# A change to a kernel

A Trainium2 kernel in raw Bass. Each change is traced through the code before it is run; then its result is given, and at the end why.

## The inputs

The reference program's inputs, by name, type and shape:

~~~text
x: float32 [16, 256, 256]
ctx_1024: float32 [16, 256, 256]
L0_attn_W_attn: float32 [256, 768]
L0_attn_b_attn: float32 [768]
L0_attn_W_proj: float32 [256, 256]
L0_attn_b_proj: float32 [256]
L0_xattn_Wq: float32 [256, 1024]
L0_xattn_bq: float32 [1024]
L0_xattn_Wk: float32 [256, 1024]
L0_xattn_bk: float32 [1024]
L0_xattn_Wv: float32 [256, 1024]
L0_xattn_bv: float32 [1024]
L0_xattn_Wo: float32 [1024, 256]
L0_xattn_bo: float32 [256]
L0_ffn_weight_q: int8 [256, 256]
L0_ffn_weight_scale: float32 [256]
L0_ffn_bias: float32 [256]
~~~

## The kernel

This version passes the check below.

~~~python
from contextlib import ExitStack
import numpy as np
import concourse.bass as bass
from concourse import mybir
NB, T, C = 16, 256, 256
P = 128
QT = T // P
KC = C // P
H = 16
D1 = C // H
D2 = 64
N2 = H * D2
SC = P + T
STEPS = 2 * H
SLOTS = 6
EPS = 1e-5
QEPS = 1e-6
ROUND = 12582912.0
BIG = 3.0e38
ROPE_BASE = 10000.0
Q_PARTS = (0, 0, 0, 1, 1, 2)
K_PARTS = (0, 1, 2, 0, 1, 0)
PRODUCTS = ((0, 0), (0, 1), (1, 0))
UNITS = [
    (0, "q0", -1), (1, "k0", -1), (2, "q1", -1), (3, "k1", -1), (7, "o2", -2), (8, "v0", -1),
    (9, "v1", -1), (10, "q2", -1), (11, "xT", 1), (12, "k2", -1), (13, "qq", 1), (14, "q3", -1),
    (15, "xqT", -2), (16, "kk", 1), (17, "ffn", -2), (18, "v2", -1), (19, "vv", 1), (20, "v3", -1),
    (21, "k3", -1), (22, "ctxT", 0), (23, "o1", 0), (29, "x1T", 0),
]
EARLY = ("k0", "v0", "k1", "v1", "k2", "v2", "k3", "v3")
EARLY_STEP = 24
MIDDLE_STEPS = (15, 19)
O2_STEPS = (4, 5, 6, 7)
LOOP_FROM, LOOP_TO = 3, NB - 1
OUT_USES = 2 + H // 2
def there(b):
    return not isinstance(b, int) or 0 <= b < NB
def head_of(i, t):
    if t < 0:
        i, t = i - 1, t + STEPS
    b = i if t < H else i - 1
    if not there(b):
        return None
    if isinstance(i, int) and i == 0:
        count = t
    elif isinstance(i, int) and i == NB:
        count = STEPS * NB - 2 * H + t
    else:
        count = STEPS * i + (t - H)
    return (1, b, t, count) if t < H else (2, b, t - H, count)
def out_use(i, t):
    if t < 0:
        i, t = i - 1, t + STEPS
    if t < H:
        use = t // 8 if isinstance(i, int) and i == 0 else OUT_USES * i + (t // 8 - 8)
        return use, t % 8 == 0, t % 8 == 7
    p = (t - H) // 2
    use = OUT_USES * NB - 8 + p if isinstance(i, int) and i == NB else OUT_USES * i + (p - 6)
    return use, t % 2 == 0, t % 2 == 1
def copy_slot(t):
    t %= STEPS
    return t % 6 if t < 24 else t % 4
def group_of(t):
    size = 4 if t % STEPS < H else 2
    return t - t % size, t - t % size + size
def slot_free(i, t):
    last = max(u for u in range(t - STEPS, t) if copy_slot(u) == copy_slot(t))
    head = head_of(i, group_of(last)[1] - 1)
    return head[3] + 1 if head else 0
def out_parity(t):
    t %= STEPS
    return (t // 8 if t < H else (t - H) // 2) % 2
def units_of(i):
    units = [(step, what, n % 2) for n, (step, what, off) in enumerate(UNITS)
             if there(i + off) and not (isinstance(i, int) and i + off == 0 and what in EARLY)]
    if isinstance(i, int) and i == 0:
        units += [(EARLY_STEP + n, what, (n + 1) % 2) for n, what in enumerate(EARLY)]
        units.sort(key=lambda u: u[0])
    return units
def uses_before(i, what):
    units = units_of(i)
    place = [u[1] for u in units].index(what)
    bank = units[place][2]
    before = [u for j in range(-1, i) for u in units_of(j)] + units[:place]
    return bank, sum(u[2] == bank for u in before)
def bank_use(i, what, back=0):
    if isinstance(i, int):
        body = i - back
        return uses_before(0 if body == 1 and what in EARLY else body, what)
    per_body = len(UNITS) // 2
    bank, first = uses_before(LOOP_FROM - back, what)
    assert uses_before(LOOP_FROM + 1 - back, what) == (bank, first + per_body)
    return bank, per_body * i + (first - per_body * LOOP_FROM)
def units_at(i, t):
    return [what for step, what, _ in units_of(i) if step == t]
def wait(engine, sem, value):
    if isinstance(value, int) and value <= 0:
        return
    engine.wait_ge(sem, value)
def build(nc, x, ctx_in, w_attn, bqk, bqk_swapped, bv1, w_proj, b_proj, wq, bq, wk, bk, wv, bv, wo, bo,
          wf, wf_scale, bf, ident_in, rel_in, mask_in, rope_in, rope_col_in, out):
    f32, f32r, bf16, i8 = mybir.dt.float32, mybir.dt.float32r, mybir.dt.bfloat16, mybir.dt.int8
    ACT = mybir.ActivationFunctionType
    ALU = mybir.AluOpType
    AX = mybir.AxisListType
    start = 2 ** (-2 ** (-(np.log2(H) - 3)))
    slopes = [float(np.float32(start * start ** h)) for h in range(H)]
    with ExitStack() as stack:
        def sb(name, shape, dt=f32):
            return stack.enter_context(nc.sbuf_tensor(name, shape, dt))
        def bank(name):
            return stack.enter_context(nc.psum_tensor(name, [P, 512], f32))
        def sem(name):
            return stack.enter_context(nc.semaphore(name))
        w1_hl = [sb(f"w1_{n}", [P, KC, 3 * C], f32r) for n in "hl"]
        wq_hl = [sb(f"wq_{n}", [P, KC, N2], f32r) for n in "hl"]
        wk_hl = [sb(f"wk_{n}", [P, KC, N2], f32r) for n in "hl"]
        wv_hl = [sb(f"wv_{n}", [P, KC, N2], f32r) for n in "hl"]
        rope_col = sb("rope_col", [P, 2, 4])
        bqk_c = sb("bqk_c", [P, 2, 4])
        bqk_t = sb("bqk_t", [P, 2, 4])
        bqk_r = sb("bqk_r", [P, 4])
        bv1_c = sb("bv1_c", [P, KC])
        wp = sb("wp", [P, KC, C])
        bp_b = sb("bp_b", [P, C])
        bq_c = sb("bq_c", [P, N2 // P])
        bk_c = sb("bk_c", [P, N2 // P])
        bv_c = sb("bv_c", [P, N2 // P])
        wo_s = sb("wo_s", [P, N2 // P, C])
        bo_b = sb("bo_b", [P, C])
        wf_w = sb("wf_w", [P, KC, C // 4], mybir.dt.int32)
        wfT = sb("wfT", [P, KC, C], bf16)
        ws_b = sb("ws_b", [P, C])
        bf_b = sb("bf_b", [P, C])
        ident = sb("ident", [P, P])
        ident_b = sb("ident_b", [P, P], bf16)
        mask1 = sb("mask1", [P, T])
        alibi = sb("alibi", [P, H, T])
        minus_half = sb("minus_half", [P, QT])
        x_in = sb("x_in", [P, QT, C])
        c_in = sb("c_in", [P, QT, C])
        xT_hl = [sb(f"xT_{n}", [P, KC, T], f32r) for n in "hl"]
        qk1 = sb("qk1", [P, 4, T])
        parts = sb("parts", [P, 2, 3, KC, T], bf16)
        q_st = sb("q_st", [SLOTS * D1, H, T], bf16)
        k_st = sb("k_st", [SLOTS * D1, H, T], bf16)
        v1 = sb("v1", [P, QT, H // 2, 64])
        resid1 = sb("resid1", [P, QT, C])
        y1T = sb("y1T", [P, KC, T])
        x1 = sb("x1", [P, QT, C])
        x1T_hl = [sb(f"x1T_{n}", [P, KC, T], f32r) for n in "hl"]
        cT_hl = [sb(f"cT_{n}", [P, KC, T], f32r) for n in "hl"]
        q2 = sb("q2", [P, H // 2, T])
        k2 = sb("k2", [P, H // 2, T])
        v2 = sb("v2", [P, QT, N2])
        y2T = sb("y2T", [P, H // 2, T])
        w1 = alibi[:, 0:6].rearrange("p (k n) t -> p k (n t)", k=KC)
        w1r = alibi[:, 6:10].rearrange("p (k n) t -> p k (n t)", k=KC)
        rope = alibi[:, 10:14].rearrange("p (k n) t -> p k (n t)", k=KC)
        rope_t = y2T[:, 0:4].rearrange("p (k n) t -> p k (n t)", k=KC)
        rel, mask2 = y2T[:, 4], y2T[:, 5]
        wq_raw, wk_raw = (a[:].rearrange("p (k n) t -> p k (n t)", k=KC) for a in (q2, k2))
        wv_raw = v2
        resid2 = sb("resid2", [P, QT, C])
        x2 = sb("x2", [P, QT, C])
        resid3 = x2
        xq = sb("xq", [P, QT, C], bf16)
        xqT = sb("xqT", [P, KC, T], bf16)
        y_out = sb("y_out", [P, QT, C])
        x_div = y_out
        amax = sb("amax", [P, QT])
        x_inv = sb("x_inv", [P, QT])
        x_scale = sb("x_scale", [P, QT])
        ln_t = sb("ln_t", [P, QT, C])
        ln_s = [sb(f"ln_s{n}", [P, QT, 6]) for n in range(3)]
        ln_mv = [sb(f"ln_mv{n}", [P, QT, 2]) for n in range(3)]
        ln_v = [sb(f"ln_v{n}", [P, QT]) for n in range(3)]
        ln_r = [sb(f"ln_r{n}", [P, QT]) for n in range(3)]
        masked = sb("masked", [P, 2, SC])
        neg_max = sb("neg_max", [P, 2, 2])
        probs = sb("probs", [P, 2, SC])
        probsT = sb("probsT", [P, 6, SC])
        sums = sb("sums", [P, 2, H, QT])
        recip_h = sb("recip_h", [P, 2, QT, 8])
        recip = sb("recip", [P, 2, QT, P])
        recipT = recip[:].rearrange("p o q d -> p o (q d)")
        wf_b = probs[:, 0, 0:KC * C // 2].bitcast(bf16).rearrange("p (k c) -> p k c", k=KC)
        parts_dram = nc.dram_tensor("parts_dram", (2, 3, KC, P, T), bf16, kind="Internal").ap()
        score_bank = [bank(f"score_bank{n}") for n in range(2)]
        probsT_bank = [bank(f"probsT_bank{n}") for n in range(2)]
        out_bank = [bank(f"out_bank{n}") for n in range(2)]
        proj_bank = [bank(f"proj_bank{n}") for n in range(2)]
        ident_loaded = sem("ident_loaded")
        loaded_first = sem("loaded_first")
        loaded_rest = sem("loaded_rest")
        tables_loaded = sem("tables_loaded")
        setup_pool = sem("setup_pool")
        setup_dve = sem("setup_dve")
        rotated = sem("rotated")
        wf_turned = sem("wf_turned")
        bias_products = sem("bias_products")
        setup_act = sem("setup_act")
        waited = sem("waited")
        x_loaded = sem("x_loaded")
        c_loaded = sem("c_loaded")
        parts_ready = sem("parts_ready")
        parts_stored = sem("parts_stored")
        stacks_loaded = sem("stacks_loaded")
        resid1_ready = sem("resid1_ready")
        resid2_ready = sem("resid2_ready")
        resid3_ready = sem("resid3_ready")
        scale_steps = sem("scale_steps")
        high_ready = sem("high_ready")
        xT_high = sem("xT_high")
        xq_steps = sem("xq_steps")
        acc_ready = sem("acc_ready")
        ln_steps = [sem(f"ln_steps{n}") for n in range(3)]
        ln_dev = [sem(f"ln_dev{n}") for n in range(3)]
        out_stored = sem("out_stored")
        scores_ready = sem("scores_ready")
        max_ready = sem("max_ready")
        probs_ready = sem("probs_ready")
        turned = sem("turned")
        turned_copied = sem("turned_copied")
        pv_done = sem("pv_done")
        recip_h_ready = sem("recip_h_ready")
        recip_ready = sem("recip_ready")
        out_full = sem("out_full")
        recipT_ready = sem("recipT_ready")
        out_taken = sem("out_taken")
        proj_full = [sem(f"proj_full{n}") for n in range(2)]
        proj_taken = [sem(f"proj_taken{n}") for n in range(2)]
        FIRST_LOADS, TABLE_LOADS, REST_LOADS = 5, 3, 14
        FIRST_SETUP = 7
        SETUP = FIRST_SETUP + 2 + H + 3 + 2
        STACK_LOADS = 2 * SLOTS
        PARTS = 6
        LN_VECTOR = 5
        block = stack.enter_context(nc.Block())
        def bodies(engine, body, after_first=lambda: None):
            body(-1)
            after_first()
            for i in range(LOOP_FROM):
                body(i)
            with engine.Fori(LOOP_FROM, LOOP_TO) as i:
                body(i)
            for i in range(LOOP_TO, NB + 2):
                body(i)
        def wait_alone(engine, sem, value):
            engine.wait_ge(sem, value)
            if not isinstance(value, int):
                engine.sem_inc(waited, 1)
        def wait_taken(engine, i, what, back=0):
            n, before = bank_use(i, what, back)
            wait_alone(engine, proj_taken[n], before + 1)
        def tiles(ap):
            return ap.rearrange("(t p) c -> p t c", p=P)
        @block.sync
        def _(sp):
            sp.dma_start(ident[:], ident_in).then_inc(ident_loaded, 16)
            sp.dma_start(x_in[:], tiles(x[0])).then_inc(x_loaded, 16)
            for loaded, loads in (
                (loaded_first, ((w1, tiles(w_attn)), (rope, rope_in.partition_broadcast(P)))),
                (tables_loaded, ((rel, rel_in), (mask2, mask_in[1]), (mask1[:], mask_in[0]))),
                (loaded_rest, (
                    (bq_c[:], bq), (bk_c[:], bk), (bv1_c[:], bv1), (bv_c[:], bv),
                    (bp_b[:], b_proj.partition_broadcast(P)), (bo_b[:], bo.partition_broadcast(P)),
                    (wf_w[:], tiles(wf)), (wk_raw, tiles(wk)), (wv_raw[:], tiles(wv)), (wq_raw, tiles(wq)),
                    (wp[:], tiles(w_proj)), (wo_s[:], tiles(wo)), (ws_b[:], wf_scale.partition_broadcast(P)),
                    (bf_b[:], bf.partition_broadcast(P)),
                )),
            ):
                for dst, src in loads:
                    sp.dma_start(dst, src).then_inc(loaded, 16)
            def body(i):
                if there(i + 1) and there(i):
                    wait_taken(sp, i, "xT", back=1)
                    sp.wait_ge(resid1_ready, i + 1)
                    sp.dma_start(x_in[:], tiles(x[i + 1])).then_inc(x_loaded, 16)
                if there(i):
                    if there(i - 1):
                        wait_taken(sp, i, "ctxT", back=1)
                    sp.dma_start(c_in[:], tiles(ctx_in[i])).then_inc(c_loaded, 16)
                if there(i + 1):
                    b = i + 1
                    for n, (st, order) in enumerate(((q_st, Q_PARTS), (k_st, K_PARTS))):
                        wait_alone(sp, parts_ready, PARTS * b + 3 * n + 3)
                        if there(i):
                            wait_alone(sp, stacks_loaded, 16 * SLOTS * (2 * b - 1 + n))
                        sp.dma_start(parts_dram[n].rearrange("l c p t -> p (l c) t"),
                                     parts[:, n].rearrange("p l c t -> p (l c) t")).then_inc(parts_stored, 16)
                        wait_alone(sp, parts_stored, 32 * b + 16 * n + 16)
                        if there(i):
                            sp.wait_ge(scores_ready, head_of(i, H - 1)[3] + 1)
                        for s in range(SLOTS):
                            sp.dma_start(
                                st[s * D1:(s + 1) * D1],
                                parts_dram[n, order[s]].rearrange("c (h d) t -> d (c h) t", d=D1),
                            ).then_inc(stacks_loaded, 16)
                if there(i - 2):
                    sp.wait_ge(ln_steps[2], LN_VECTOR * (i - 2) + LN_VECTOR)
                    sp.dma_start(tiles(out[i - 2]), y_out[:]).then_inc(out_stored, 16)
            bodies(sp, body)
            sp.wait_ge(out_stored, 16 * NB + 16)
            sp.wait_ge(parts_stored, 32 * NB)
        @block.gpsimd
        def _(pool):
            pool.sem_inc(out_stored, 16)
            nc.gpsimd.memset(minus_half[:], -0.5)
            nc.gpsimd.memset(v1[:], 0.0).then_inc(setup_pool, 1)
            pool.wait_ge(setup_pool, 1)
            def deviation(n, b):
                wait_alone(pool, ln_steps[n], LN_VECTOR * b + 3)
                nc.gpsimd.tensor_scalar(ln_v[n][:], ln_mv[n][:, :, 1], EPS, None, ALU.add).then_inc(ln_dev[n], 1)
                pool.wait_ge(ln_dev[n], 2 * b + 1)
                nc.gpsimd.tensor_tensor(ln_r[n][:], ln_v[n][:], minus_half[:], ALU.pow).then_inc(ln_dev[n], 1)
            def body(i):
                if there(i - 2):
                    b = i - 2
                    deviation(1, b)
                    pool.wait_ge(xq_steps, 4 * b + 2)
                    nc.gpsimd.tensor_tensor(resid3[:], x2[:], bf_b[:].unsqueeze(1).to_broadcast([P, QT, C]),
                                            ALU.add).then_inc(resid3_ready, 1)
                if there(i - 1):
                    b = i - 1
                    pool.wait_ge(ln_steps[0], LN_VECTOR * b + 5)
                    wait(pool, ln_steps[1], LN_VECTOR * (b - 1) + 1 if there(b - 1) else 0)
                    nc.gpsimd.tensor_tensor(resid2[:], x1[:], bo_b[:].unsqueeze(1).to_broadcast([P, QT, C]),
                                            ALU.add).then_inc(resid2_ready, 1)
                if there(i + 1):
                    b = i + 1
                    for n, what in enumerate(("qq", "kk")):
                        cs = slice(KC * n, KC * n + KC)
                        wait_taken(pool, i, what)
                        nc.gpsimd.tensor_tensor(qk1[:, cs], qk1[:, cs], parts[:, n, 0], ALU.subtract
                                                ).then_inc(parts_ready, 1)
                        pool.wait_ge(parts_ready, PARTS * b + 3 * n + 2)
                        nc.gpsimd.tensor_tensor(parts[:, n, 2], qk1[:, cs], parts[:, n, 1], ALU.subtract
                                                ).then_inc(parts_ready, 1)
                if there(i - 2):
                    deviation(2, i - 2)
                if there(i):
                    deviation(0, i)
                if there(i + 1):
                    b = i + 1
                    if there(i):
                        pool.wait_ge(ln_steps[0], LN_VECTOR * i + 1)
                    else:
                        pool.wait_ge(setup_dve, SETUP)
                    pool.wait_ge(x_loaded, 16 * b + 16)
                    nc.gpsimd.tensor_tensor(resid1[:], x_in[:], bp_b[:].unsqueeze(1).to_broadcast([P, QT, C]),
                                            ALU.add).then_inc(resid1_ready, 1)
            bodies(pool, body, lambda: pool.wait_ge(loaded_rest, 16 * REST_LOADS))
        @block.scalar
        def _(act):
            for dst, src in ((rope_col[:], rope_col_in), (bqk_c[:, 0], bqk), (bqk_c[:, 1], bqk_swapped)):
                act.dma_start(dst, src).then_inc(loaded_first, 16)
            act.wait_ge(loaded_first, 16 * FIRST_LOADS)
            for n in range(2):
                act.wait_ge(setup_dve, 3 + n)
                nc.scalar.copy(w1_hl[0][:, :, n * C:(n + 1) * C], w1r[:, :, n * C:(n + 1) * C]).then_inc(setup_act, 1)
            nc.scalar.copy(w1_hl[0][:, :, 2 * C:], w1[:, :, 2 * C:]).then_inc(setup_act, 1)
            def rest_of_setup():
                act.wait_ge(loaded_rest, 16 * REST_LOADS)
                for (high, _), raw in ((wk_hl, wk_raw), (wv_hl, wv_raw[:]), (wq_hl, wq_raw)):
                    nc.scalar.copy(high[:], raw).then_inc(setup_act, 1)
                act.wait_ge(wf_turned, 1)
                nc.scalar.copy(wfT[:], score_bank[0][:].bitcast(bf16)[:, 0:KC * C].rearrange("p (k o) -> p k o", k=KC)
                               ).then_inc(setup_act, 1)
            def unit(i, what):
                bank_n, before = bank_use(i, what)
                full, taken = proj_full[bank_n], proj_taken[bank_n]
                pb = proj_bank[bank_n]
                if what == "xT":
                    act.wait_ge(full, before + 1)
                    nc.scalar.copy(xT_hl[0][:], pb[:].rearrange("p (k t) -> p k t", k=KC)).then_inc(xT_high, 1)
                elif what == "vv":
                    act.wait_ge(full, before + 1)
                    for q in range(QT):
                        dst = v1[:, q].rearrange("p j (a d) -> p j a d", d=D1)[:, :, 0:4:3, :]
                        done = nc.scalar.copy(
                            dst, pb[:, q * C:(q + 1) * C].rearrange("p (j e d) -> p j e d", e=2, d=D1))
                    done.then_inc(taken, 1)
                elif what[0] == "v":
                    n = int(what[1])
                    lo = 512 * (n // 2)
                    act.wait_ge(full, before + 1)
                    nc.scalar.copy(v2[:, n % 2, lo:lo + 512], pb[:]).then_inc(taken, 1)
                elif what in ("qq", "kk"):
                    n, c0 = (0, 0) if what == "qq" else (1, KC)
                    act.wait_ge(full, before + 1)
                    if there(i):
                        wait_alone(act, parts_stored, 32 * (i + 1))
                    for dst in (qk1[:, c0:c0 + KC], parts[:, n, 0]):
                        for c in range(KC):
                            done = nc.scalar.activation(dst[:, c], pb[:, c * T:(c + 1) * T], ACT.Identity,
                                                        bias=bqk_r[:, c0 + c:c0 + c + 1])
                    done.then_inc(taken, 1)
                elif what in ("ctxT", "x1T"):
                    act.wait_ge(full, before + 1)
                    dst = cT_hl[0] if what == "ctxT" else x1T_hl[0]
                    nc.scalar.copy(dst[:], pb[:].rearrange("p (k t) -> p k t", k=KC)).then_inc(high_ready, 1)
                elif what == "xqT":
                    act.wait_ge(full, before + 1)
                    nc.scalar.copy(xqT[:], pb[:].bitcast(bf16)[:, 0:KC * T].rearrange("p (k t) -> p k t", k=KC)
                                   ).then_inc(taken, 1)
                elif what[0] in "qk":
                    dst, bias = (q2, bq_c) if what[0] == "q" else (k2, bk_c)
                    act.wait_ge(full, before + 1)
                    for n in range(2):
                        p = 2 * int(what[1]) + n
                        done = nc.scalar.activation(dst[:, p], pb[:, n * T:(n + 1) * T], ACT.Identity,
                                                    bias=bias[:, p:p + 1])
                    done.then_inc(taken, 1)
            def body(i):
                for t in range(STEPS):
                    if head := head_of(i, t):
                        kind, _, h, n = head
                        act.wait_ge(max_ready, n + 1)
                        wait(act, turned, n - 1)
                        for q, (lo, hi) in enumerate(((0, P), (P, SC))):
                            done = nc.scalar.activation(probs[:, t % 2, lo:hi], masked[:, t % 2, lo:hi], ACT.Exp,
                                                        bias=neg_max[:, t % 2, q:q + 1], scale=-1.0,
                                                        accum_out=sums[:, kind - 1, h, q:q + 1])
                        done.then_inc(probs_ready, 1)
                    if head := head_of(i, t - 2):
                        use, _, last = out_use(i, t - 2)
                        if last:
                            heads, o = 8 if head[0] == 1 else 2, out_parity(t - 2)
                            act.wait_ge(recip_h_ready, use + 1)
                            wait(act, out_taken, use - 1)
                            nc.scalar.copy(
                                recip[:, o].rearrange("p q (h d) -> p q h d", h=heads),
                                recip_h[:, o, :, 0:heads].unsqueeze(3).to_broadcast([P, QT, heads, P // heads]),
                            ).then_inc(recip_ready, 1)
                    if head_of(i, t - 4):
                        use, _, last = out_use(i, t - 4)
                        if last:
                            act.wait_ge(out_full, use + 1)
                            o = out_parity(t - 4)
                            nc.scalar.copy(recipT[:, o], out_bank[o][:, T:2 * T]).then_inc(recipT_ready, 1)
                    for what in units_at(i, t):
                        unit(i, what)
                    if t in MIDDLE_STEPS and there(i + 1):
                        n = MIDDLE_STEPS.index(t)
                        cs = slice(KC * n, KC * n + KC)
                        wait_alone(act, parts_ready, PARTS * (i + 1) + 3 * n + 1)
                        nc.scalar.copy(parts[:, n, 1], qk1[:, cs]).then_inc(parts_ready, 1)
            bodies(act, body, rest_of_setup)
        @block.vector
        def _(dve):
            dve.wait_ge(setup_pool, 1)
            dve.wait_ge(loaded_first, 16 * FIRST_LOADS)
            nc.vector.tensor_tensor(bqk_t[:], bqk_c[:], rope_col[:], ALU.mult).then_inc(setup_dve, 1)
            dve.wait_ge(setup_dve, 1)
            nc.vector.tensor_tensor(bqk_r[:], bqk_t[:, 0], bqk_t[:, 1], ALU.add).then_inc(setup_dve, 1)
            for n in range(2):
                cs = slice(n * C, (n + 1) * C)
                for k in range(KC):
                    pair = w1[:, k, cs].rearrange("p (c two) -> p c two", two=2)
                    sin = rope[:, 1, cs].rearrange("p (c two) -> p c two", two=2)
                    dst = rope_t[:, k, cs].rearrange("p (c two) -> p c two", two=2)
                    for e in range(2):
                        nc.vector.tensor_tensor(dst[:, :, e], pair[:, :, 1 - e], sin[:, :, e], ALU.mult)
                    done = nc.vector.tensor_tensor(w1r[:, k, cs], w1[:, k, cs], rope[:, 0, cs], ALU.mult)
                done.then_inc(rotated, 1)
                dve.wait_ge(rotated, n + 1)
                nc.vector.tensor_tensor(w1r[:, :, cs], w1r[:, :, cs], rope_t[:, :, cs], ALU.add).then_inc(setup_dve, 1)
            for n, src in enumerate((w1r[:, :, 0:C], w1r[:, :, C:], w1[:, :, 2 * C:])):
                dve.wait_ge(setup_act, 1 + n)
                if n < 2:
                    dve.wait_ge(setup_dve, 3 + n)
                nc.vector.tensor_tensor(w1_hl[1][:, :, n * C:(n + 1) * C], src,
                                        w1_hl[0][:, :, n * C:(n + 1) * C].bitcast(f32),
                                        ALU.subtract).then_inc(setup_dve, 1)
            def rest_of_setup():
                dve.wait_ge(tables_loaded, 16 * TABLE_LOADS)
                dve.wait_ge(setup_dve, FIRST_SETUP)
                for h in range(H):
                    nc.vector.scalar_tensor_tensor(alibi[:, h], rel, 8.0 * slopes[h], mask2,
                                                   ALU.mult, ALU.add).then_inc(setup_dve, 1)
                dve.wait_ge(loaded_rest, 16 * REST_LOADS)
                nc.vector.tensor_copy(ident_b[:], ident[:]).then_inc(setup_dve, 1)
                nc.vector.tensor_copy(wf_b, wf_w[:].bitcast(i8)).then_inc(setup_dve, 1)
                for n, ((high, low), raw) in enumerate(((wk_hl, wk_raw), (wv_hl, wv_raw[:]), (wq_hl, wq_raw))):
                    dve.wait_ge(setup_act, 4 + n)
                    nc.vector.tensor_tensor(low[:], raw, high[:].bitcast(f32), ALU.subtract).then_inc(setup_dve, 1)
                dve.wait_ge(bias_products, 1)
                for n, dst in enumerate((bp_b, bo_b)):
                    nc.vector.tensor_tensor(dst[:], dst[:], out_bank[n][:, 0:C], ALU.add).then_inc(setup_dve, 1)
                dve.wait_ge(setup_dve, SETUP)
            def norm_statistics(n, b):
                for q in range(QT):
                    done = nc.vector.bn_stats(ln_s[n][:, q], ln_t[:, q])
                done.then_inc(ln_steps[n], 1)
            def norm_moments(n, b):
                wait_alone(dve, ln_steps[n], LN_VECTOR * b + 1)
                for q in range(QT):
                    nc.vector.bn_aggr(ln_mv[n][:, q], ln_s[n][:, q]).then_inc(ln_steps[n], 1)
            def norm_apply(n, b, dst):
                dve.wait_ge(ln_dev[n], 2 * b + 2)
                for q in range(QT):
                    nc.vector.tensor_scalar(dst[:, q], ln_t[:, q], ln_mv[n][:, q, 0:1], ln_r[n][:, q:q + 1],
                                            ALU.subtract, ALU.mult).then_inc(ln_steps[n], 1)
            def unit(i, what):
                bank_n, before = bank_use(i, what)
                full, taken = proj_full[bank_n], proj_taken[bank_n]
                pb = proj_bank[bank_n]
                halves = pb[:].rearrange("p (q c) -> p q c", q=QT)
                if what == "xT":
                    dve.wait_ge(xT_high, i + 2)
                    nc.vector.tensor_tensor(xT_hl[1][:], halves, xT_hl[0][:].bitcast(f32), ALU.subtract
                                            ).then_inc(taken, 1)
                elif what in ("ctxT", "x1T"):
                    high, low = cT_hl if what == "ctxT" else x1T_hl
                    dve.wait_ge(high_ready, 2 * i + (1 if what == "ctxT" else 2))
                    nc.vector.tensor_tensor(low[:], halves, high[:].bitcast(f32), ALU.subtract).then_inc(taken, 1)
                elif what in ("o1", "o2"):
                    n, b, resid, resid_ready = ((0, i, resid1, resid1_ready) if what == "o1" else
                                                (1, i - 2, resid2, resid2_ready))
                    last, of = (2, i - 2) if what == "o1" else (0, i - 1) if there(i - 1) else (2, i - 3)
                    if there(of):
                        wait_alone(dve, ln_steps[last], LN_VECTOR * of + LN_VECTOR)
                    dve.wait_ge(full, before + 1)
                    dve.wait_ge(resid_ready, b + 1)
                    nc.vector.tensor_tensor(ln_t[:], halves, resid[:], ALU.add).then_inc(taken, 1)
                elif what == "ffn":
                    b = i - 2
                    wait_alone(dve, ln_steps[1], LN_VECTOR * b + LN_VECTOR)
                    dve.wait_ge(full, before + 1)
                    for q in range(QT):
                        done = nc.vector.scalar_tensor_tensor(ln_t[:, q], halves[:, q], x_scale[:, q:q + 1], ws_b[:],
                                                              ALU.mult, ALU.mult)
                    done.then_inc(taken, 1)
            def row_scales(b):
                s = scale_steps
                dve.wait_ge(ln_steps[1], LN_VECTOR * b + 5)
                nc.vector.tensor_reduce(amax[:], x2[:], AX.X, ALU.max, apply_absolute_value=True).then_inc(s, 1)
                dve.wait_ge(s, 3 * b + 1)
                nc.vector.tensor_scalar(x_scale[:], amax[:], QEPS, 1.0 / 127.0, ALU.max, ALU.mult).then_inc(s, 1)
                dve.wait_ge(s, 3 * b + 2)
                nc.vector.reciprocal(x_inv[:], x_scale[:]).then_inc(s, 1)
            def divide(b):
                dve.wait_ge(scale_steps, 3 * b + 3)
                dve.wait_ge(out_stored, 16 * b + 16)
                for q in range(QT):
                    nc.vector.tensor_scalar(x_div[:, q], x2[:, q], x_inv[:, q:q + 1], ROUND, ALU.mult, ALU.add
                                            ).then_inc(xq_steps, 1)
            def quantise(b):
                dve.wait_ge(xq_steps, 4 * b + 2)
                nc.vector.tensor_scalar(x_div[:], x_div[:], ROUND, -128.0, ALU.subtract, ALU.max).then_inc(xq_steps, 1)
                dve.wait_ge(xq_steps, 4 * b + 3)
                nc.vector.tensor_scalar(xq[:], x_div[:], 127.0, None, ALU.min).then_inc(xq_steps, 1)
            def body(i):
                for t in range(STEPS):
                    if head := head_of(i, t):
                        kind, _, h, n = head
                        wait(dve, probs_ready, n - 1)
                        wait_alone(dve, scores_ready, n + 1)
                        for q, (lo, hi) in enumerate(((0, P), (P, SC))):
                            done = nc.vector.tensor_tensor_reduce(
                                out=masked[:, t % 2, lo:hi], in0=score_bank[t % 2][:, lo:hi],
                                in1=(mask1 if kind == 1 else alibi[:, h])[:, T - (hi - lo):T],
                                scale=-0.25 if kind == 1 else -0.125, scalar=BIG, op0=ALU.add, op1=ALU.min,
                                accum_out=neg_max[:, t % 2, q:q + 1])
                        done.then_inc(max_ready, 1)
                    if head := head_of(i, t - 2):
                        kind, _, h, n = head
                        dve.wait_ge(turned, n + 1)
                        wait(dve, pv_done, slot_free(i, t - 2))
                        nc.vector.tensor_copy(probsT[:, copy_slot(t - 2)], probsT_bank[t % 2][:, 0:SC]).then_inc(turned_copied, 1)
                        if out_use(i, t - 2)[2]:
                            heads = 8 if kind == 1 else 2
                            of = sums[:, kind - 1, h + 1 - heads:h + 1]
                            dst = recip_h[:, out_parity(t - 2), :, 0:heads]
                            if kind == 1:
                                nc.vector.reciprocal(dst.rearrange("p q (j e) -> p q j e", e=2),
                                                     of.rearrange("p (e j) q -> p q j e", e=2)
                                                     ).then_inc(recip_h_ready, 1)
                            else:
                                nc.vector.reciprocal(dst, of.rearrange("p h q -> p q h")).then_inc(recip_h_ready, 1)
                    if head := head_of(i, t - 5):
                        kind, _, h, n = head
                        use, _, last = out_use(i, t - 5)
                        if last:
                            dve.wait_ge(recipT_ready, use + 1)
                            o = out_parity(t - 5)
                            dst = y1T[:, h // 8] if kind == 1 else y2T[:, h // 2]
                            nc.vector.tensor_tensor(dst, out_bank[o][:, 0:T], recipT[:, o], ALU.mult
                                                    ).then_inc(out_taken, 1)
                    for what in ([u for u in units_at(i, t - 1) if u in ("xT", "ctxT", "x1T")]
                                 + [u for u in units_at(i, t) if u not in ("xT", "ctxT", "x1T")]):
                        unit(i, what)
                    if there(i - 2):
                        b = i - 2
                        if t == 8:
                            wait_taken(dve, i, "o2")
                            norm_statistics(1, b)
                        if t == 9:
                            norm_moments(1, b)
                        if t == 10:
                            norm_apply(1, b, x2)
                        if t == 11:
                            row_scales(b)
                        if t == 12:
                            divide(b)
                        if t == 13:
                            quantise(b)
                        if t == 18:
                            wait_taken(dve, i, "ffn")
                            dve.wait_ge(resid3_ready, b + 1)
                            nc.vector.tensor_tensor(ln_t[:], ln_t[:], resid3[:], ALU.add).then_inc(acc_ready, 1)
                        if t == 19:
                            dve.wait_ge(acc_ready, b + 1)
                            norm_statistics(2, b)
                        if t == 20:
                            norm_moments(2, b)
                        if t == 22:
                            norm_apply(2, b, y_out)
                    if there(i):
                        if t == 24:
                            wait_taken(dve, i, "o1")
                            norm_statistics(0, i)
                        if t == 25:
                            norm_moments(0, i)
                        if t == 27:
                            if there(i - 1):
                                dve.wait_ge(resid2_ready, i)
                            norm_apply(0, i, x1)
            bodies(dve, body, rest_of_setup)
        @block.tensor
        def _(pe):
            pe.wait_ge(ident_loaded, 16)
            pe.wait_ge(setup_pool, 1)
            def rest_of_setup():
                pe.wait_ge(loaded_rest, 16 * REST_LOADS)
                for ob, bias, w, chunks in ((out_bank[0], bv1_c, wp, KC), (out_bank[1], bv_c, wo_s, N2 // P)):
                    for k in range(chunks):
                        done = nc.tensor.matmul(ob[:, 0:C], bias[:, k:k + 1].to_broadcast([P, P]), w[:, k],
                                                start=(k == 0), stop=(k == chunks - 1))
                done.then_inc(bias_products, 1)
                pe.wait_ge(setup_dve, FIRST_SETUP + H + 2)
                turned_w = score_bank[0][:].bitcast(bf16)
                for k in range(KC):
                    for o in range(KC):
                        done = nc.tensor.transpose(turned_w[:, k * C + o * P:k * C + (o + 1) * P],
                                                   wf_b[:, o, k * P:(k + 1) * P], ident_b[:])
                done.then_inc(wf_turned, 1)
                pe.wait_ge(setup_act, 7)
                pe.wait_ge(setup_dve, SETUP)
            def turn(pb, src):
                for k in range(KC):
                    for q in range(QT):
                        done = nc.tensor.transpose(pb[:, k * T + q * P:k * T + (q + 1) * P],
                                                   src[:, q, k * P:(k + 1) * P], ident[:])
                return done
            def by_channel(pb, n, w_hl, col, src_hl):
                steps = [(k, w, s) for k in range(KC) for w, s in PRODUCTS]
                for m, (k, w, s) in enumerate(steps):
                    done = nc.tensor.matmul(pb[:, n * T:(n + 1) * T], w_hl[w][:, k, col:col + P], src_hl[s][:, k],
                                            start=(m == 0), stop=(m == len(steps) - 1))
                return done
            def by_token(out_ap, src_hl, q, w_hl, lo, hi):
                steps = [(k, w, s) for k in range(KC) for w, s in PRODUCTS]
                for m, (k, w, s) in enumerate(steps):
                    done = nc.tensor.matmul(out_ap, src_hl[s][:, k, q * P:(q + 1) * P], w_hl[w][:, k, lo:hi],
                                            start=(m == 0), stop=(m == len(steps) - 1))
                return done
            def by_token_whole(out_ap, srcT, q, w, chunks):
                for k in range(chunks):
                    done = nc.tensor.matmul(out_ap, srcT[:, k, q * P:(q + 1) * P], w[:, k],
                                            start=(k == 0), stop=(k == chunks - 1))
                return done
            def unit(i, what):
                if what == "o2":
                    return
                bank_n, before = bank_use(i, what)
                pb = proj_bank[bank_n]
                wait(pe, proj_taken[bank_n], before)
                def operand(of, back=0):
                    if bank_use(i, of, back)[0] != bank_n:
                        wait_taken(pe, i, of, back)
                if what == "xT":
                    pe.wait_ge(x_loaded, 16 * (i + 1) + 16)
                    done = turn(pb, x_in)
                elif what in ("qq", "kk"):
                    operand("xT")
                    if not there(i):
                        pe.wait_ge(setup_dve, 5 if what == "qq" else 6)
                    for c in range(KC):
                        done = by_channel(pb, c, w1_hl, (0 if what == "qq" else C) + c * P, xT_hl)
                elif what == "vv":
                    if not there(i):
                        pe.wait_ge(setup_dve, FIRST_SETUP)
                    for q in range(QT):
                        done = by_token(pb[:, q * C:(q + 1) * C], xT_hl, q, w1_hl, 2 * C, 3 * C)
                elif what == "o1":
                    pe.wait_ge(out_taken, out_use(i, H - 1)[0] + 1)
                    for q in range(QT):
                        done = by_token_whole(pb[:, q * C:(q + 1) * C], y1T, q, wp, KC)
                elif what == "ctxT":
                    pe.wait_ge(c_loaded, 16 * i + 16)
                    done = turn(pb, c_in)
                elif what == "x1T":
                    pe.wait_ge(ln_steps[0], LN_VECTOR * i + 5)
                    done = turn(pb, x1)
                elif what[0] in "qk":
                    if what == "q0":
                        operand("x1T", back=1)
                    if what == "k0":
                        operand("ctxT", back=0 if isinstance(i, int) and i == 0 else 1)
                    for n in range(2):
                        p = 2 * int(what[1]) + n
                        w_hl, src_hl = (wq_hl, x1T_hl) if what[0] == "q" else (wk_hl, cT_hl)
                        done = by_channel(pb, n, w_hl, p * P, src_hl)
                elif what[0] == "v":
                    n = int(what[1])
                    lo = 512 * (n // 2)
                    done = by_token(pb[:], cT_hl, n % 2, wv_hl, lo, lo + 512)
                elif what == "xqT":
                    pe.wait_ge(xq_steps, 4 * (i - 2) + 4)
                    pbh = pb[:].bitcast(bf16)
                    for k in range(KC):
                        for q in range(QT):
                            done = nc.tensor.transpose(pbh[:, k * T + q * P:k * T + (q + 1) * P],
                                                       xq[:, q, k * P:(k + 1) * P], ident_b[:])
                elif what == "ffn":
                    operand("xqT")
                    for q in range(QT):
                        done = by_token_whole(pb[:, q * C:(q + 1) * C], xqT, q, wfT, KC)
                done.then_inc(proj_full[bank_n], 1)
            def o2_piece(i, m):
                bank_n, before = bank_use(i, "o2")
                q, half, chunks = m // 2, m % 2, N2 // P // 2
                if m == 0:
                    wait(pe, proj_taken[bank_n], before)
                    pe.wait_ge(out_taken, out_use(i, -1 - H // 2)[0] + 1)
                if m == 1:
                    pe.wait_ge(out_taken, out_use(i, -1)[0] + 1)
                for k in range(half * chunks, (half + 1) * chunks):
                    done = nc.tensor.matmul(proj_bank[bank_n][:, q * C:(q + 1) * C], y2T[:, k, q * P:(q + 1) * P],
                                            wo_s[:, k], start=(k == 0), stop=(k == N2 // P - 1))
                if m == len(O2_STEPS) - 1:
                    done.then_inc(proj_full[bank_n], 1)
            def scores(i, t):
                kind, b, h, n = head_of(i, t)
                sbk = score_bank[t % 2]
                wait(pe, max_ready, n - 1)
                if h == 0 and kind == 1:
                    pe.wait_ge(stacks_loaded, 16 * STACK_LOADS * b + 16 * STACK_LOADS)
                if kind == 2 and h % 4 == 0:
                    wait_taken(pe, i, f"q{h // 4}")
                    wait_taken(pe, i, f"k{h // 4}")
                for q, (lo, hi) in enumerate(((0, P), (P, SC))):
                    if kind == 1:
                        lhsT, rhs = q_st[:, h, q * P:(q + 1) * P], k_st[:, h, 0:hi - lo]
                    else:
                        r = D2 * (h % 2)
                        lhsT, rhs = q2[r:r + D2, h // 2, q * P:(q + 1) * P], k2[r:r + D2, h // 2, 0:hi - lo]
                    done = nc.tensor.matmul(sbk[:, lo:hi], lhsT, rhs, start=True, stop=True)
                done.then_inc(scores_ready, 1)
            def turn_probs(n, s):
                pe.wait_ge(probs_ready, n + 1)
                wait(pe, turned_copied, n - 1)
                for c in range(3):
                    done = nc.tensor.transpose(probsT_bank[s][:, c * P:(c + 1) * P],
                                               probs[:, s, c * P:(c + 1) * P], ident[:])
                done.then_inc(turned, 1)
            def times_v(i, t):
                kind, b, h, n = head_of(i, t)
                use, first, _ = out_use(i, t)
                ob = out_bank[out_parity(t)]
                size = 4 if kind == 1 else 2
                pe.wait_ge(turned_copied, n + size)
                if first:
                    wait(pe, out_taken, use - 1)
                if kind == 1 and h == 0:
                    wait_taken(pe, i, "vv", back=1)
                if kind == 2 and h % 8 == 0:
                    wait_taken(pe, i, f"v{h // 4}")
                    wait_taken(pe, i, f"v{h // 4 + 1}")
                for kt, (lo, plo, phi) in enumerate(((0, 0, T), (P, T, SC))):
                    for g in range(h, h + size):
                        if kind == 1:
                            j, e = g % 4, g % 8 // 4
                            r, m, opens, closes = 32 * j, 32, e == 0, e == 1
                            v = v1[:, kt, g // 8 * 4 + j, 32 * e:32 * e + 32]
                        else:
                            r, m, opens, closes = D2 * (g % 2), D2, True, True
                            v = v2[:, kt, g * D2:(g + 1) * D2]
                        done = nc.tensor.matmul(ob[r:r + m, lo:T], v, probsT[:, copy_slot(t + g - h), plo:phi],
                                                start=opens and kt == 0, stop=closes and kt == 1,
                                                skip_group_check=True)
                done.then_inc(pv_done, size)
            def turn_recip(i, t):
                use, _, last = out_use(i, t)
                if last:
                    pe.wait_ge(recip_ready, use + 1)
                    ob = out_bank[out_parity(t)]
                    for q in range(QT):
                        done = nc.tensor.transpose(ob[:, T + q * P:T + (q + 1) * P], recip[:, out_parity(t), q],
                                                   ident[:])
                    done.then_inc(out_full, 1)
            def body(i):
                for t in range(STEPS):
                    if head_of(i, t):
                        scores(i, t)
                    if head := head_of(i, t - 2):
                        turn_probs(head[3], t % 2)
                    first, end = group_of(t - 4)
                    if end == t - 3 and head_of(i, first):
                        times_v(i, first)
                    if head_of(i, t - 4):
                        turn_recip(i, t - 4)
                    if t in O2_STEPS and there(i - 2):
                        o2_piece(i, O2_STEPS.index(t))
                    for what in units_at(i, t):
                        unit(i, what)
            bodies(pe, body, rest_of_setup)
_OUT = ((NB, T, C), "float32")
def constants():
    rows = np.arange(P, dtype=np.float32)[:, None]
    rel = ((rows + P) - np.arange(T, dtype=np.float32)[None, :]).astype(np.float32)
    mask = np.stack([np.where(rel >= 0, 0, -1e30), np.where(rel >= 0, 0, -8e9)]).astype(np.float32)
    theta = (1.0 / np.float32(ROPE_BASE) ** (np.arange(0, D1, 2, dtype=np.float32) / np.float32(D1))).astype(np.float32)
    ang = (np.arange(H, dtype=np.float32)[:, None] * theta[None, :]).astype(np.float32)
    cos = np.repeat(np.cos(ang), 2, 1).reshape(C)
    sin = np.stack([-np.sin(ang), np.sin(ang)], -1).reshape(C)
    rope = np.stack([np.tile(cos, 2), np.tile(sin, 2)]).astype(np.float32)
    rope_col = np.stack([np.tile(v.reshape(KC, P).T, (1, 2)) for v in (cos, sin)], 1).astype(np.float32)
    return {"ident": np.eye(P, dtype=np.float32), "rel": rel, "mask": mask,
            "rope": rope, "rope_col": np.ascontiguousarray(rope_col)}
def kernel(**inputs):
    import concourse.bacc as bacc
    from concourse.bass_utils import run_bass_kernel_spmd as run
    a = {k: np.asarray(v) for k, v in inputs.items()}
    b_attn = a["L0_attn_b_attn"]
    def shared_rows(v, axis):
        shape = v.shape[:axis] + (H // 8, 2, 4, D1) + v.shape[axis + 1:]
        return np.swapaxes(v.reshape(shape), axis + 1, axis + 2).reshape(v.shape)
    w_attn = a["L0_attn_W_attn"]
    const = constants()
    arrays = {
        "x": a["x"], "ctx": a["ctx_1024"], "w_attn": np.concatenate([w_attn[:, :2 * C], shared_rows(w_attn[:, 2 * C:], 1)], 1),
        "bqk": b_attn[:2 * C].reshape(4, P).T,
        "bqk_swapped": b_attn[:2 * C].reshape(C, 2)[:, ::-1].reshape(4, P).T,
        "bv1": shared_rows(b_attn[2 * C:], 0).reshape(-1, P).T, "w_proj": shared_rows(a["L0_attn_W_proj"], 0), "b_proj": a["L0_attn_b_proj"],
        "wq": a["L0_xattn_Wq"], "bq": a["L0_xattn_bq"].reshape(-1, P).T,
        "wk": a["L0_xattn_Wk"], "bk": a["L0_xattn_bk"].reshape(-1, P).T,
        "wv": a["L0_xattn_Wv"], "bv": a["L0_xattn_bv"].reshape(-1, P).T, "wo": a["L0_xattn_Wo"], "bo": a["L0_xattn_bo"],
        "wf": np.ascontiguousarray(a["L0_ffn_weight_q"]).view(np.int32), "wf_scale": a["L0_ffn_weight_scale"], "bf": a["L0_ffn_bias"],
        "ident": const["ident"], "rel": const["rel"], "mask": const["mask"],
        "rope": const["rope"], "rope_col": const["rope_col"],
    }
    nc = bacc.Bacc("TRN2", target_bir_lowering=False, num_devices=1)
    args = []
    for name in arrays:
        arrays[name] = np.ascontiguousarray(arrays[name])
        args.append(nc.dram_tensor(f"in_{name}", arrays[name].shape, mybir.dt.from_np(arrays[name].dtype),
                                   kind="ExternalInput").ap())
    args.append(nc.dram_tensor("out", _OUT[0], mybir.dt.float32, kind="ExternalOutput").ap())
    build(nc, *args)
    r = run(nc, [{f"in_{name}": v for name, v in arrays.items()}], core_ids=[0])
    return r.results[0]["out"]
~~~

## The check

Each version is built for the chip and then run in the instruction-level simulator with its race detector on. The run must end, and the outputs must be finite and agree with the reference within bounds. A version can fail by a data race, a semaphore race, a deadlock, NaN or inf, wrong values, a read of memory that it has not written, or a refusal by the build. The simulator fills memory that was never written with NaN and refuses most reads of bytes that still belong to an earlier tile. The race detector takes semaphore waits and drains, with what follows from them, as order. Queue order serves between TensorE's matmuls and transposes, except in the row-tile case below; on another engine it does not order a compute instruction's write after an earlier compute instruction's read, whatever the distance. It also counts as data races, when nothing orders them, two engines on one PSUM bank and 32-partition quadrant, reads included; two matmuls from different row tiles of one tiling mode into one bank and quadrant; and two Pool instructions in which different Q7 cores both read or both write the same 16 partitions, the cores being counted from each operand's start partition. A wait on an engine's compute instruction covers its earlier compute instructions. Most reads of SBUF or PSUM bytes last written under another tensor's name are refused, padding included.

## Change 1, to the kernel above

~~~diff
--- before.py
+++ after.py
@@ -29,7 +29,7 @@
 ]
 EARLY = ("k0", "v0", "k1", "v1", "k2", "v2", "k3", "v3")
 EARLY_STEP = 24
-MIDDLE_STEPS = (15, 19)
+MIDDLE_STEPS = (16, 19)
 O2_STEPS = (4, 5, 6, 7)
 LOOP_FROM, LOOP_TO = 3, NB - 1
 OUT_USES = 2 + H // 2
@@ -283,12 +283,13 @@
                     sp.dma_start(c_in[:], tiles(ctx_in[i])).then_inc(c_loaded, 16)
                 if there(i + 1):
                     b = i + 1
-                    for n, (st, order) in enumerate(((q_st, Q_PARTS), (k_st, K_PARTS))):
+                    for n in range(2):
                         wait_alone(sp, parts_ready, PARTS * b + 3 * n + 3)
                         if there(i):
-                            wait_alone(sp, stacks_loaded, 16 * SLOTS * (2 * b - 1 + n))
+                            wait_alone(sp, stacks_loaded, 16 * SLOTS * 2 * b)
                         sp.dma_start(parts_dram[n].rearrange("l c p t -> p (l c) t"),
                                      parts[:, n].rearrange("p l c t -> p (l c) t")).then_inc(parts_stored, 16)
+                    for n, (st, order) in enumerate(((q_st, Q_PARTS), (k_st, K_PARTS))):
                         wait_alone(sp, parts_stored, 32 * b + 16 * n + 16)
                         if there(i):
                             sp.wait_ge(scores_ready, head_of(i, H - 1)[3] + 1)
~~~

### Trace

1. Hunks, in order.
- `MIDDLE_STEPS` goes from (15, 19) to (16, 19): the ScalarE copy into `parts[:, 0, 1]` moves one step. It touches `qk1`, `parts` and `parts_ready`.
- The sync loop is split. Both stores to `parts_dram` now go first (`parts_ready`, `stacks_loaded`, `parts_stored`), and the threshold before each store becomes `16 * SLOTS * 2 * b`. A second loop then waits on `parts_stored` and loads `q_st` and `k_st`.

2. Does moving the copy to step 16 close a cycle? ScalarE at t=16 first runs `unit(i, "kk")`, then the copy, which waits `parts_ready >= 6(i+1)+1`. Pool produces that value after `wait_taken(pool, i, "qq")`, and qq is taken at step 13. The kk unit waits on `full` and on `parts_stored >= 32*(i+1)`. TensorE fills kk from `w1_hl` and `xT_hl` after bank takes by ScalarE or VectorE, none of which needs Pool's second subtraction. Pool asks for kk only after `parts_ready >= 6b+2`, and ScalarE's kk take precedes its copy in program order. No cycle.

3. Do the `parts_ready` counts keep their order? For b=0: Pool 1, ScalarE 2, Pool 3, Pool 4, ScalarE 5, Pool 6. Pool's increment 4 follows its wait for 2, and ScalarE's second copy at step 19 waits for 4. The same chain gives 7 to 12 for b=1 and 91 to 96 for b=15. `units_at` does not use `MIDDLE_STEPS`, so bank uses do not move. This closes.

4. Is the overwrite of `parts[:, 0, 1]` safe against the previous store? ScalarE waits `parts_stored >= 32*(i+1)` in its qq unit at step 13. That is all stores through batch i: 32 at i=0, 480 at i=14. It is a complete total, so it covers both earlier stores.

5. Is the new `stacks_loaded` threshold reachable and unambiguous? For b=1 it is 192, all 12 loads of batch 0; for b=15 it is 2880, all loads of batches 0 to 14. Batch b's loads are issued only later, in the second loop, so no other increment can count. TensorE scores of batch b-1 also needed that total. It protects both halves of `parts_dram` from loads still reading them.

6. Are the stack overwrites ordered after their readers? `sp.wait_ge(scores_ready, head_of(i, H - 1)[3] + 1)` still stands before each group of six loads. For i=0 it asks for 16, meaning all self-attention scores of batch 0. This closes.

7. Which increments can meet the waits on `parts_stored`? At b=0, sync now does:
- wait `parts_ready >= 3`, issue store 0, +16;
- wait `parts_ready >= 6`, issue store 1, +16;
- wait `parts_stored >= 16`, load `q_st` from `parts_dram[0]`;
- wait `parts_stored >= 32`, load `k_st`.
Before the change the wait for 16 stood between the two stores, so only store 0 could supply it.

8. Does anything else make store 0 complete before store 1 starts? Store 1 is preceded by `parts_ready >= 6`, which comes from Pool and ScalarE arithmetic on the kk half. At i=-1 the ScalarE `parts_stored` wait is skipped by `if there(i)`. For later i it asks for `32*(i+1)`, which excludes the current store 0. The sync wait on `stacks_loaded` covers only the previous batch's loads. No link requires store 0's completion.

9. Could the common queue supply that order? The Trainium skill's DMA page says that completion is not FIFO per issuing engine, and that with two DMAs in flight on one semaphore, the later one's engine completions can fill the earlier count. Thus `parts_stored >= 16` can be satisfied by store 1, or by a mixture. In a middle batch b=7 the wait is 240 over a base of 224, again with both stores outstanding. At b=15 it is 496 over 480, with the same ambiguity.

10. What follows from that early pass? The `q_st` loads would read `parts_dram[0]` while store 0 may still write it, a data race as a consequence. The later wait for 32 is a complete total, and so are the ScalarE waits. The final `32 * NB` = 512 is also complete.

11. Forecast: the step move and the stack threshold hold. The intermediate wait on `parts_stored` has two unordered increments that can meet it, already at the prologue, whatever the usual timing gap between the stores. The ambiguous semaphore wait is met before the DRAM read that depends on it, so a semaphore race ranks first and a data race on `parts_dram` second.

Verdict before the run: it fails with a semaphore race (chance of passing: 6 in 100).

### Result

The version failed with a semaphore race.

~~~text
SemaphoreRace: SP (I-78) waits for semaphore $114 parts_stored >= 16, which can be met by SP (I-74) (incremented it to 16) and also by SP (I-76) (incremented it to 32): on hardware the wait may pass after either.
~~~

## Trying a fix

Steps 7 to 9 found it: SP (I-74) and SP (I-76) are the two stores at b=0, and either can meet `parts_stored >= 16`. The loads need a complete total, `32 * b + 32`. One such wait before both load groups keeps the split.

~~~diff
--- before.py
+++ after.py
@@ -290,6 +290,6 @@
                         sp.dma_start(parts_dram[n].rearrange("l c p t -> p (l c) t"),
                                      parts[:, n].rearrange("p l c t -> p (l c) t")).then_inc(parts_stored, 16)
+                    wait_alone(sp, parts_stored, 32 * b + 32)
                     for n, (st, order) in enumerate(((q_st, Q_PARTS), (k_st, K_PARTS))):
-                        wait_alone(sp, parts_stored, 32 * b + 16 * n + 16)
                         if there(i):
                             sp.wait_ge(scores_ready, head_of(i, H - 1)[3] + 1)
~~~

The wait for `32 * b + 32` needs both stores in full, and the next batch's stores are issued after it on SP, so no uncounted increment races. ScalarE's waits and the final one already use complete totals. Both stores depend only on `parts_ready` and the previous batch's loads, so no cycle appears. The remaining risk is a fault around `MIDDLE_STEPS` or `stacks_loaded` that the first message hid; the traced counts there close, which leaves it small. Chance of passing: 93 in 100.

The patched version passed the check.

The pass confirms that the complete total removes the ambiguous wait, and shows no second fault behind it; the patched version was not run on a chip. The patch cures the fault but adds more order than needed: the `q_st` loads read only `parts_dram[0]`, yet they now wait for store 1 too, which gives up their overlap with it. The two stores may still overlap. A completion semaphore for each store would let each group of loads wait for its own store alone.

## Why change 1 failed

The rule: an increment that a `parts_stored` wait does not count must be ordered after that wait, or after the increments that the wait counts. Store 1's increment was ordered after neither; the message and the Trainium skill's DMA page bear this out. In the first kernel the wait stood between the two stores, so store 1 was issued only after store 0 had met it.

A chip could be harmed: the `q_st` loads could read stale `parts_dram[0]`. No chip run shows it (not run).

The trace in hindsight. The forecast before the first run was right. Steps 7 to 9 decided it, and their numbers hold when recounted: 240 over 224 at b=7, 496 over 480 at b=15. The early read that step 10 expected as a consequence is absent from the patched version, where the `q_st` loads follow the whole of both stores. That version keeps `MIDDLE_STEPS = (16, 19)`, the `2 * b` threshold and the `scores_ready` wait, so its pass agrees with steps 2 to 6 in the simulator.

To carry over. When a reordering puts two DMAs in flight before the wait that used to separate them, check every intermediate threshold on their shared semaphore: while nothing orders the second's increment after the first's or after the wait, only the full total of both says on that semaphore that a given one of the two has landed.
